# Cleanup of the adaLN megakernel's setup code and semaphore tables, with an explicit weight-split wait on the tensor engine before the layer-0 expert FFN

A Trainium2 kernel in raw Bass, reviewed for correctness before it was run.

## The reference

~~~python
import numpy as np
import jax
import jax.numpy as jnp
def _softmax(x, axis=-1):
    return jax.nn.softmax(x, axis=axis)
def _gelu(x):
    return jax.nn.gelu(x, approximate=True)
def _silu(x):
    return jax.nn.silu(x)
def _sigmoid(x):
    return jax.nn.sigmoid(x)
def _layernorm(x, axis=-1, eps=1e-05):
    m = jnp.mean(x, axis=axis, keepdims=True)
    v = jnp.var(x, axis=axis, keepdims=True)
    return (x - m) / jnp.sqrt(v + eps)
def _scatter_add(tgt, idx, src, axis=0):
    return tgt.at[idx].add(src)
def _segment_sum(src, seg, n):
    return jax.ops.segment_sum(src, seg, n)
kernel_name = 'mk_adaln_d2_jaxref_r8_ec44b1'
def setup_inputs(seed: int=0):
    np.random.seed(seed)
    _w = jnp.asarray
    def _L0_attn_setup():
        import jax, jax.numpy as jnp
        import numpy as np
        B, T, C = (2, 256, 128)
        N_HEAD = 16
        WINDOW = 64
        ROPE_BASE = 10000.0
        def _apply_rotary(x, cos, sin):
            d = x.shape[-1] // 2
            x1, x2 = (x[..., :d], x[..., d:])
            return jnp.concatenate([x1 * cos + x2 * sin, -x1 * sin + x2 * cos], axis=-1)
        key = jax.random.key(seed)
        k1, k2, k3 = jax.random.split(key, 3)
        x = jax.random.normal(k1, (B, T, C), dtype=jnp.float32)
        w_attn = jax.random.normal(k2, (3 * C, C), dtype=jnp.float32) * 0.02
        w_proj = jax.random.normal(k3, (C, C), dtype=jnp.float32) * 0.02
        return {'x': x, 'w_attn': w_attn, 'w_proj': w_proj}
    _L0_attn_in = _L0_attn_setup()
    def _L0_ffn_setup():
        import jax, jax.numpy as jnp
        import numpy as np
        B, S, D = (2, 256, 128)
        M = 256
        E = 8
        TOP_K = 2
        key = jax.random.key(seed)
        ks = jax.random.split(key, 5)
        std = 0.02
        return {'residual': jax.random.normal(ks[0], (B, S, D), jnp.float32), 'W_router': jax.random.normal(ks[1], (D, E), jnp.float32) * std, 'W_gate': jax.random.normal(ks[2], (E, D, M), jnp.float32) * std, 'b_gate': jnp.zeros((E, M), jnp.float32), 'W_up': jax.random.normal(ks[3], (E, D, M), jnp.float32) * std, 'b_up': jnp.zeros((E, M), jnp.float32), 'W_out': jax.random.normal(ks[4], (E, M, D), jnp.float32) * std, 'b_out': jnp.zeros((E, D), jnp.float32)}
    _L0_ffn_in = _L0_ffn_setup()
    _L0_c = _w((lambda *s: np.random.randn(*s).astype(np.float32) * 0.05)(16, 128))
    _L0_wmod = _w((lambda *s: np.random.randn(*s).astype(np.float32) * 0.05)(128, 6 * 128) * 128 ** (-0.5))
    def _L1_attn_setup():
        import jax, jax.numpy as jnp
        import numpy as np
        T, B, E, H = (256, 2, 128, 16)
        D = E // H
        MAX_REL = 16
        def _rel_idx(lq, lk):
            d = jnp.arange(lk)[None, :] - jnp.arange(lq)[:, None]
            return jnp.clip(d, -MAX_REL, MAX_REL) + MAX_REL
        key = jax.random.key(seed)
        ks = jax.random.split(key, 11)
        s = 1.0 / np.sqrt(E)
        inp = {'query': jax.random.normal(ks[0], (T, B, E), dtype=jnp.float32), 'Wq': jax.random.normal(ks[1], (E, E), dtype=jnp.float32) * s, 'bq': jnp.zeros((E,), dtype=jnp.float32), 'Wk': jax.random.normal(ks[2], (E, E), dtype=jnp.float32) * s, 'bk': jnp.zeros((E,), dtype=jnp.float32), 'Wv': jax.random.normal(ks[3], (E, E), dtype=jnp.float32) * s, 'bv': jnp.zeros((E,), dtype=jnp.float32), 'Wo': jax.random.normal(ks[4], (E, E), dtype=jnp.float32) * s, 'bo': jnp.zeros((E,), dtype=jnp.float32), 'rk_table': jax.random.normal(ks[5], (2 * MAX_REL + 1, D), dtype=jnp.float32) * 0.05, 'rv_table': jax.random.normal(ks[6], (2 * MAX_REL + 1, D), dtype=jnp.float32) * 0.05}
        return inp
    _L1_attn_in = _L1_attn_setup()
    def _L1_ffn_setup():
        import jax, jax.numpy as jnp
        import numpy as np
        E = 8
        D = 128
        DO = 128
        R = 64
        H = 32
        B, T = (8, 256)
        key = jax.random.key(seed)
        ks = jax.random.split(key, 12)
        s = lambda k, shape, fan: jax.random.normal(k, shape, jnp.float32) / np.sqrt(fan)
        return {'x': jax.random.normal(ks[0], (B, T, D), jnp.float32), 'W_base': s(ks[1], (D, DO), D), 'b_base': jnp.zeros((DO,), jnp.float32), 'Wd1': s(ks[2], (E, D, H), D), 'bd1': jnp.zeros((E, H), jnp.float32), 'Wd2': s(ks[3], (E, H, D), H), 'bd2': jnp.zeros((E, D), jnp.float32), 'Wa_down': s(ks[4], (E, D, R), D), 'ba_down': jnp.zeros((E, R), jnp.float32), 'Wa_up': s(ks[5], (E, R, DO), R), 'ba_up': jnp.zeros((E, DO), jnp.float32)}
    _L1_ffn_in = _L1_ffn_setup()
    _L1_c = _w((lambda *s: np.random.randn(*s).astype(np.float32) * 0.05)(16, 128))
    _L1_wmod = _w((lambda *s: np.random.randn(*s).astype(np.float32) * 0.05)(128, 6 * 128) * 128 ** (-0.5))
    _d = {'L0_attn_x': _L0_attn_in['x'], 'L0_attn_w_attn': _L0_attn_in['w_attn'], 'L0_attn_w_proj': _L0_attn_in['w_proj'], 'L0_ffn_W_router': _L0_ffn_in['W_router'], 'L0_ffn_W_gate': _L0_ffn_in['W_gate'], 'L0_ffn_b_gate': _L0_ffn_in['b_gate'], 'L0_ffn_W_up': _L0_ffn_in['W_up'], 'L0_ffn_b_up': _L0_ffn_in['b_up'], 'L0_ffn_W_out': _L0_ffn_in['W_out'], 'L0_ffn_b_out': _L0_ffn_in['b_out'], 'L0_c': _L0_c, 'L0_wmod': _L0_wmod, 'L1_attn_Wq': _L1_attn_in['Wq'], 'L1_attn_bq': _L1_attn_in['bq'], 'L1_attn_Wk': _L1_attn_in['Wk'], 'L1_attn_bk': _L1_attn_in['bk'], 'L1_attn_Wv': _L1_attn_in['Wv'], 'L1_attn_bv': _L1_attn_in['bv'], 'L1_attn_Wo': _L1_attn_in['Wo'], 'L1_attn_bo': _L1_attn_in['bo'], 'L1_attn_rk_table': _L1_attn_in['rk_table'], 'L1_attn_rv_table': _L1_attn_in['rv_table'], 'L1_ffn_W_base': _L1_ffn_in['W_base'], 'L1_ffn_b_base': _L1_ffn_in['b_base'], 'L1_ffn_Wd1': _L1_ffn_in['Wd1'], 'L1_ffn_bd1': _L1_ffn_in['bd1'], 'L1_ffn_Wd2': _L1_ffn_in['Wd2'], 'L1_ffn_bd2': _L1_ffn_in['bd2'], 'L1_ffn_Wa_down': _L1_ffn_in['Wa_down'], 'L1_ffn_ba_down': _L1_ffn_in['ba_down'], 'L1_ffn_Wa_up': _L1_ffn_in['Wa_up'], 'L1_ffn_ba_up': _L1_ffn_in['ba_up'], 'L1_c': _L1_c, 'L1_wmod': _L1_wmod}
    _x0 = _d['L0_attn_x']
    _d['L0_attn_x'] = jax.random.normal(jax.random.fold_in(jax.random.key(seed), 1), (16, 256, 128), dtype=_x0.dtype)
    del _x0
    return _d
def reference(L0_attn_x, L0_attn_w_attn, L0_attn_w_proj, L0_ffn_W_router, L0_ffn_W_gate, L0_ffn_b_gate, L0_ffn_W_up, L0_ffn_b_up, L0_ffn_W_out, L0_ffn_b_out, L0_c, L0_wmod, L1_attn_Wq, L1_attn_bq, L1_attn_Wk, L1_attn_bk, L1_attn_Wv, L1_attn_bv, L1_attn_Wo, L1_attn_bo, L1_attn_rk_table, L1_attn_rv_table, L1_ffn_W_base, L1_ffn_b_base, L1_ffn_Wd1, L1_ffn_bd1, L1_ffn_Wd2, L1_ffn_bd2, L1_ffn_Wa_down, L1_ffn_ba_down, L1_ffn_Wa_up, L1_ffn_ba_up, L1_c, L1_wmod):
    def _L0_attn_ref(x, w_attn, w_proj):
        import jax, jax.numpy as jnp
        import numpy as np
        B, T, C = (2, 256, 128)
        N_HEAD = 16
        WINDOW = 64
        ROPE_BASE = 10000.0
        def _apply_rotary(x, cos, sin):
            d = x.shape[-1] // 2
            x1, x2 = (x[..., :d], x[..., d:])
            return jnp.concatenate([x1 * cos + x2 * sin, -x1 * sin + x2 * cos], axis=-1)
        Bb, Tt, Cc = x.shape
        H = N_HEAD
        D = Cc // H
        qkv = x @ w_attn.T
        q, k, v = jnp.split(qkv, 3, axis=2)
        q = q.reshape(Bb, Tt, H, D)
        k = k.reshape(Bb, Tt, H, D)
        v = v.reshape(Bb, Tt, H, D)
        inv_freq = 1.0 / ROPE_BASE ** (jnp.arange(0, D, 2, dtype=jnp.float32) / D)
        freqs = jnp.outer(jnp.arange(Tt, dtype=jnp.float32), inv_freq)
        cos = jnp.cos(freqs)[None, :, None, :]
        sin = jnp.sin(freqs)[None, :, None, :]
        q = _apply_rotary(q, cos, sin)
        k = _apply_rotary(k, cos, sin)
        pos = jnp.arange(Tt)
        diff = pos[:, None] - pos[None, :]
        mask = (diff >= 0) & (diff <= WINDOW)
        scale = 1.0 / jnp.sqrt(jnp.asarray(D, dtype=q.dtype))
        scores = jnp.einsum('bqhd,bkhd->bhqk', q, k) * scale
        scores = jnp.where(mask[None, None, :, :], scores, jnp.asarray(-1e+30, scores.dtype))
        attn = jax.nn.softmax(scores, axis=-1)
        y = jnp.einsum('bhqk,bkhd->bqhd', attn, v).reshape(Bb, Tt, Cc)
        return y @ w_proj.T
    def _L0_ffn_ref(residual, W_router, W_gate, b_gate, W_up, b_up, W_out, b_out):
        import jax, jax.numpy as jnp
        import numpy as np
        B, S, D = (2, 256, 128)
        M = 256
        E = 8
        TOP_K = 2
        router_logits = jnp.einsum('bsd,de->bse', residual, W_router)
        router_probs = jax.nn.softmax(router_logits, axis=-1)
        top_k_probs, top_k_idx = jax.lax.top_k(router_probs, TOP_K)
        top_k_probs = top_k_probs / (jnp.sum(top_k_probs, -1, keepdims=True) + 1e-08)
        one_hot = jax.nn.one_hot(top_k_idx, E, dtype=residual.dtype)
        expert_weights = jnp.einsum('bsk,bske->bse', top_k_probs, one_hot)
        gate = jax.nn.silu(jnp.einsum('bsd,edm->ebsm', residual, W_gate) + b_gate[:, None, None, :])
        up = jnp.einsum('bsd,edm->ebsm', residual, W_up) + b_up[:, None, None, :]
        hidden = gate * up
        expert_out = jnp.einsum('ebsm,emd->ebsd', hidden, W_out) + b_out[:, None, None, :]
        output = jnp.einsum('bse,ebsd->bsd', expert_weights, expert_out)
        return output
    def _L1_attn_ref(query, Wq, bq, Wk, bk, Wv, bv, Wo, bo, rk_table, rv_table):
        import jax, jax.numpy as jnp
        import numpy as np
        T, B, E, H = (256, 2, 128, 16)
        D = E // H
        MAX_REL = 16
        def _rel_idx(lq, lk):
            d = jnp.arange(lk)[None, :] - jnp.arange(lq)[:, None]
            return jnp.clip(d, -MAX_REL, MAX_REL) + MAX_REL
        t, b, e = query.shape
        scale = D ** (-0.5)
        q = (query @ Wq.T + bq) * scale
        k = query @ Wk.T + bk
        v = query @ Wv.T + bv
        q = q.reshape(t, b * H, D).transpose(1, 0, 2)
        k = k.reshape(t, b * H, D).transpose(1, 0, 2)
        v = v.reshape(t, b * H, D).transpose(1, 0, 2)
        scores = jnp.einsum('ntd,nsd->nts', q, k)
        rk = rk_table[_rel_idx(t, t)]
        scores = scores + jnp.einsum('ntd,tsd->nts', q, rk)
        probs = jax.nn.softmax(scores, axis=-1)
        rv = rv_table[_rel_idx(t, t)]
        attn = jnp.einsum('nts,nsd->ntd', probs, v) + jnp.einsum('nts,tsd->ntd', probs, rv)
        attn = attn.transpose(1, 0, 2).reshape(t, b, e)
        return attn @ Wo.T + bo
    def _L1_ffn_ref(x, W_base, b_base, Wd1, bd1, Wd2, bd2, Wa_down, ba_down, Wa_up, ba_up):
        import jax, jax.numpy as jnp
        import numpy as np
        E = 8
        D = 128
        DO = 128
        R = 64
        H = 32
        B, T = (8, 256)
        base = jnp.einsum('btd,do->bto', x, W_base) + b_base
        h = jax.nn.relu(jnp.einsum('btd,edh->ebth', x, Wd1) + bd1[:, None, None, :])
        recon = jnp.einsum('ebth,ehd->ebtd', h, Wd2) + bd2[:, None, None, :]
        losses = jnp.mean((recon - x[None]) ** 2, axis=(2, 3))
        idx = jnp.argmin(losses, axis=0)
        a = jax.nn.relu(jnp.einsum('btd,bdr->btr', x, Wa_down[idx]) + ba_down[idx][:, None, :])
        adapter_out = jnp.einsum('btr,bro->bto', a, Wa_up[idx]) + ba_up[idx][:, None, :]
        return base + adapter_out
    x = L0_attn_x
    mod = (_silu(L0_c) @ L0_wmod).reshape(L0_c.shape[0], 6, 1, -1)
    sa, ca, ga, sb, cb, gb = (mod[:, 0], mod[:, 1], mod[:, 2], mod[:, 3], mod[:, 4], mod[:, 5])
    ga = (2 * (ga >= 0) - 1) * jnp.maximum(jnp.abs(ga), 0.25)
    gb = (2 * (gb >= 0) - 1) * jnp.maximum(jnp.abs(gb), 0.25)
    h = _layernorm(x, axis=-1) * (1 + ca) + sa
    x = x + ga * _L0_attn_ref(h, L0_attn_w_attn, L0_attn_w_proj)
    h = _layernorm(x, axis=-1) * (1 + cb) + sb
    x = x + gb * _L0_ffn_ref(h, L0_ffn_W_router, L0_ffn_W_gate, L0_ffn_b_gate, L0_ffn_W_up, L0_ffn_b_up, L0_ffn_W_out, L0_ffn_b_out)
    mod = (_silu(L1_c) @ L1_wmod).reshape(L1_c.shape[0], 6, 1, -1)
    sa, ca, ga, sb, cb, gb = (mod[:, 0], mod[:, 1], mod[:, 2], mod[:, 3], mod[:, 4], mod[:, 5])
    ga = (2 * (ga >= 0) - 1) * jnp.maximum(jnp.abs(ga), 0.25)
    gb = (2 * (gb >= 0) - 1) * jnp.maximum(jnp.abs(gb), 0.25)
    h = _layernorm(x, axis=-1) * (1 + ca) + sa
    x = x + ga * _L1_attn_ref(h, L1_attn_Wq, L1_attn_bq, L1_attn_Wk, L1_attn_bk, L1_attn_Wv, L1_attn_bv, L1_attn_Wo, L1_attn_bo, L1_attn_rk_table, L1_attn_rv_table)
    h = _layernorm(x, axis=-1) * (1 + cb) + sb
    x = x + gb * _L1_ffn_ref(h, L1_ffn_W_base, L1_ffn_b_base, L1_ffn_Wd1, L1_ffn_bd1, L1_ffn_Wd2, L1_ffn_bd2, L1_ffn_Wa_down, L1_ffn_ba_down, L1_ffn_Wa_up, L1_ffn_ba_up)
    return x
_drawn_inputs = setup_inputs
def setup_inputs(seed=0):
    import zlib
    import numpy as np
    out = dict(_drawn_inputs(seed))
    spreads = {'L0_ffn_b_gate': (0.0, 0.8),
     'L0_ffn_b_up': (0.0, 0.8),
     'L0_ffn_b_out': (0.0, 0.725),
     'L1_attn_bq': (0.0, 0.8),
     'L1_attn_bk': (0.0, 2.0),
     'L1_attn_bv': (0.0, 0.1),
     'L1_attn_bo': (0.0, 0.567),
     'L1_ffn_b_base': (0.0, 0.352),
     'L1_ffn_bd1': (0.0, 0.1),
     'L1_ffn_bd2': (0.0, 0.1),
     'L1_ffn_ba_down': (0.0, 0.436),
     'L1_ffn_ba_up': (0.0, 0.336)}
    factors = {'L0_attn_w_attn': 8.0,
     'L0_attn_w_proj': 8.0,
     'L0_ffn_W_router': 3.567,
     'L0_ffn_W_gate': 8.0,
     'L0_ffn_W_up': 8.0,
     'L0_ffn_W_out': 8.0,
     'L1_attn_rk_table': 8.0,
     'L1_attn_rv_table': 8.0}
    for name, (base, spread) in spreads.items():
        noise = np.random.default_rng([zlib.crc32(name.encode()), seed]).standard_normal(out[name].shape)
        drawn = base * np.exp(spread * noise) if base else spread * noise
        out[name] = jnp.asarray(drawn.astype(out[name].dtype))
    for name, factor in factors.items():
        out[name] = (out[name] * factor).astype(out[name].dtype)
    return out
~~~

## The kernel before

This version passed the check below.

Parts that the change does not touch are left out, as marked.

~~~python
from contextlib import ExitStack
import numpy as np
import concourse.bass as bass
from concourse import mybir
F32 = mybir.dt.float32
F32R = mybir.dt.float32r
BF16 = mybir.dt.bfloat16
ALU = mybir.AluOpType
ACT = mybir.ActivationFunctionType
AX = mybir.AxisListType
NB, T, C = 16, 256, 128
P = 128
NHALF = T // P
H, D = 16, 8
WINDOW = 64
QB = 32
NQB = T // QB
WIN = WINDOW + QB
HG = 4
HPG = H // HG
E0, M = 8, 256
MT = M // P
MAXREL = 16
E1, HD1, R = 8, 32, 64
EPS = 1e-5
NEG = -1e30
def shape_constants():
# ... lines 28 to 48 left out
    return {
        "const_rope": rope, "const_masks": masks, "const_window": win.reshape(P, -1),
        "const_eye": eye, "const_pick": pick.reshape(P, -1),
        "const_order": np.tile((E0 - np.arange(E0, dtype=f))[None], (P, 1)),
    }
def build(nc, a, out):
    with ExitStack() as ctx:
        def sb(name, shape, dt=F32, until=ctx):
            return until.enter_context(nc.sbuf_tensor(name, shape, dt))
        def sem(name):
            return ctx.enter_context(nc.semaphore(name))
        x = sb("x", [P, NB, NHALF, C])
        eye = sb("eye", [P, P])
        masks = sb("masks", [P, 2 * HG])
        order = sb("order", [P, E0])
        c_t = sb("c_t", [P, 2, NB])
        silu_c = sb("silu_c", [P, 2, NB])
        w_mod = sb("w_mod", [P, 2, 6, C])
        mod = sb("mod", [P, 2, 4, NB])
        gates = sb("gates", [P, NB, 2, C])
        gate_sign = sb("gate_sign", [NB, 2, 2 * C])
        gate_size = sb("gate_size", [NB, 2, 2 * C])
        gate_rows = sb("gate_rows", [P, 2, 2 * C])
        stats = sb("stats", [P, NB, NHALF, 6])
        ln_sum = sb("ln_sum", [P, NB, NHALF])
        ln_dif = sb("ln_dif", [P, NB, NHALF])
        ln_dev = sb("ln_dev", [P, NB, NHALF])
        var_eps = sb("var_eps", [P, NB, NHALF])
        mean = sb("mean", [P, NB, NHALF])
        minus_half = sb("minus_half", [P, NB, NHALF])
        rstd = sb("rstd", [P, NB, NHALF])
        xn = sb("xn", [P, NHALF, C])
        po = ctx.enter_context(nc.psum_tensor("po", [P, 1024], F32))
        ps = [ctx.enter_context(nc.psum_tensor(f"ps{i}", [P, 512], F32)) for i in range(6)]
        ones_row = [P, 1]
        x_in = sem("x_in")
        small_in = sem("small_in")
        eye_in = sem("eye_in")
        l0_in = sem("l0_in")
        gu_in = sem("gu_in")
        all_in = sem("all_in")
        silu_done = sem("silu_done")
        mod_psum = sem("mod_psum")
        mod_done = sem("mod_done")
        rows_zero = sem("rows_zero")
        rows_psum = sem("rows_psum")
        row_sizes = sem("row_sizes")
        row_signs = sem("row_signs")
        rows_done = sem("rows_done")
        gates_psum = sem("gates_psum")
        gates_kept = sem("gates_kept")
        const_done = sem("const_done")
        st_done = sem("st_done")
        ln_steps = sem("ln_steps")
        ln_var = sem("ln_var")
        ln_rstd = sem("ln_rstd")
        def token_variances(dve, n):
            nc.vector.tensor_tensor(ln_sum[:], stats[:, :, :, 1], stats[:, :, :, 4], ALU.add)
            nc.vector.tensor_tensor(ln_dif[:], stats[:, :, :, 1], stats[:, :, :, 4], ALU.subtract)
            nc.vector.tensor_tensor(ln_dev[:], stats[:, :, :, 2], stats[:, :, :, 5], ALU.add).then_inc(ln_steps, 1)
            dve.wait_ge(ln_steps, 3 * n + 1)
            nc.vector.tensor_scalar(mean[:], ln_sum[:], 0.5, None, ALU.mult)
            nc.vector.tensor_tensor(ln_dif[:], ln_dif[:], ln_dif[:], ALU.mult).then_inc(ln_steps, 1)
            dve.wait_ge(ln_steps, 3 * n + 2)
            nc.vector.tensor_scalar(ln_dif[:], ln_dif[:], 0.25, EPS, ALU.mult, ALU.add).then_inc(ln_steps, 1)
# ... lines 114 to 218 left out
                nc.vector.scalar_tensor_tensor(out=gate_rows[0:NB], in0=gate_size[:], scalar=0.5, in1=gate_sign[:],
                                               op0=ALU.max, op1=ALU.mult).then_inc(rows_done, 1)
                dve.wait_ge(l0_in, 16 * 7)
                nc.vector.tensor_copy(window_bf[:].rearrange("p v q -> p (v q)"), window_f[:])
                nc.vector.tensor_copy(pick_bf[:], pick_f[:]).then_inc(const_done, 1)
                dve.wait_ge(x_in, 64)
                for b in range(NB):
                    for h in range(NHALF):
                        last = nc.vector.bn_stats(stats[:, b, h, :], x[:, b, h, :])
                last.then_inc(st_done, 1)
                dve.wait_ge(st_done, 1)
                token_variances(dve, 0)
        phase = ExitStack()
        h_t = sb("h_t", [P, WINDOW + T], until=phase)
        rope_c = sb("rope_c", [P, 512], until=phase)
        rope_s = sb("rope_s", [P, 512], until=phase)
        qk = sb("qk", [P, 512], until=phase)
        q_m = sb("q_m", [P, 2, NQB, HPG, QB], until=phase)
        k_m = sb("k_m", [P, 2, HG, WINDOW + T], until=phase)
        v_win = sb("v_win", [WIN, 2, NQB, C], until=phase)
        negmax = sb("negmax", [P, NQB, HG], until=phase)
        esum = sb("esum", [P, NQB, HG], until=phase)
        rsum = sb("rsum", [P, NQB, HG], until=phase)
        p_exp = sb("p_exp", [P, 2, HG, WIN], until=phase)
        p_nrm = sb("p_nrm", [P, 2, HG, WIN], until=phase)
        p_t = sb("p_t", [WIN, 2, HG * P], until=phase)
        y_t = sb("y_t", [P, 2, T], until=phase)
        upd = sb("upd", [P, NHALF, C], until=phase)
        ACT_QB = (0, 2, 5, 7)
        s0 = {n: sem("a0_" + n) for n in (
            "pads", "w_hi", "w_lo", "xn", "x_t", "h_t", "qk_psum", "v_psum", "v_sb", "rope_mul", "rope", "masked", "scores", "negmax",
            "exp", "rsum", "p_nrm", "p_t_psum", "p_t_dve", "p_t_act", "pv", "y_part", "y", "proj", "upd", "x1", "st")}
        def p_t_ready(eng, b, qb):
            if qb in ACT_QB:
                eng.wait_ge(s0["p_t_act"], len(ACT_QB) * b + ACT_QB.index(qb) + 1)
            else:
                before = sum(q in ACT_QB for q in range(qb))
                eng.wait_ge(s0["p_t_dve"], (NQB - len(ACT_QB)) * b + qb - before + 1)
        def entries(eng, entry):
            entry(0, 0, False, True)
            with eng.Fori(0, NB // 2 - 1) as pair:
                entry(2 * pair + 1, 1, True, True)
                entry(2 * pair + 2, 0, True, True)
            entry(NB - 1, 1, True, False)
        def near(b, buf, qb):
            if qb < 0:
                return b - 1, qb + NQB, 1 - buf
            if qb >= NQB:
                return b + 1, qb - NQB, 1 - buf
            return b, qb, buf
        with nc.Block() as block:
            @block.tensor
            def _(pe):
                def to_channels(b, first=False):
                    if not first:
                        pe.wait_ge(s0["v_sb"], 2 * b)
                    pe.wait_ge(s0["xn"], b + 1)
                    for h in range(NHALF):
                        last = nc.tensor.transpose(ps[1][:, h * P:(h + 1) * P], xn[:, h, :], eye[:])
                    last.then_inc(s0["x_t"], 1)
                def project_qk(b):
                    pe.wait_ge(s0["h_t"], b + 1)
                    for j in range(4):
                        last = nc.tensor.matmul(ps[j // 2][:, (j % 2) * T:(j % 2 + 1) * T], w_qkv0[:, j, :],
                                                h_t[:, WINDOW:], start=True, stop=True)
                    last.then_inc(s0["qk_psum"], 1)
                def project_v(b):
                    pe.wait_ge(s0["rope_mul"], b + 1)
                    for qb in range(NQB):
                        last = nc.tensor.matmul(ps[qb // 4][0:WIN, (qb % 4) * C:(qb % 4 + 1) * C],
                                                h_t[:, qb * QB:qb * QB + WIN], w_qkv0[:, 4, :], start=True, stop=True)
                    last.then_inc(s0["v_psum"], 1)
                def scores(b, qb, buf, free=False):
                    if not free:
                        pe.wait_ge(s0["exp"], NQB * b + qb - 1)
                    if qb == 0:
                        pe.wait_ge(s0["masked"], b + 1)
                    pst = ps[2 + qb % 2][:, 0:HG * WIN]
                    nc.tensor.matmul(pst, window_bf[:, min(qb, 2), :], pick_bf[:], start=True, stop=False)
                    nc.tensor.matmul(pst, q_m[:, buf, qb, :, :].rearrange("p h q -> p (h q)"),
                                     k_m[:, buf, :, qb * QB:qb * QB + WIN], start=False,
                                     stop=True).then_inc(s0["scores"], 1)
                def turn(b, qb, buf):
                    pe.wait_ge(s0["p_nrm"], NQB * b + qb + 1)
# ... lines 303 to 306 left out
                def attend(b, qb, buf, first=False):
                    if qb == 0:
                        pe.wait_ge(s0["v_sb"], 2 * b + 2)
                    if qb % (NQB // 2) == 0 and not first:
                        pe.wait_ge(s0["y"], 2 * b - 1 + qb // (NQB // 2))
# ... lines 312 to 323 left out
                def entry(b, buf, former, has_next):
                    for qb in range(NQB):
# ... lines 326 to 333 left out
                        if qb == 2 and has_next:
                            if former:
                                pe.wait_ge(s0["upd"], b)
                            project_qk(b + 1)
                        if qb == 4 and has_next:
                            project_v(b + 1)
                        if qb == 6 and former:
                            if has_next:
                                pe.wait_ge(s0["v_sb"], 2 * b + 4)
                            finish(b - 1, 1 - buf)
                pe.wait_ge(s0["pads"], 1)
                to_channels(0, first=True)
                project_qk(0)
# ... lines 347 to 355 left out
            def _(act):
                def modulate(b):
                    act.wait_ge(s0["x_t"], b + 1)
                    nc.scalar.activation(h_t[:, WINDOW:], ps[1][:, 0:T], ACT.Identity, scale=mod[:, 0, 1, bass.ds(b, 1)],
                                         bias=mod[:, 0, 0, bass.ds(b, 1)]).then_inc(s0["h_t"], 1)
                def values(b, buf):
                    act.wait_ge(s0["v_psum"], b + 1)
                    for i in range(2):
                        nc.scalar.copy(v_win[:, buf, 4 * i:4 * i + 4, :].rearrange("p q c -> p (q c)"),
                                       ps[i][0:WIN, :]).then_inc(s0["v_sb"], 1)
                def from_psum(b, qb, buf, free=False):
                    act.wait_ge(s0["p_t_psum"], NQB * b + qb + 1)
# ... lines 368 to 370 left out
                def entry(b, buf, former, has_next):
                    for qb in range(NQB):
                        act.wait_ge(s0["negmax"], NQB * b + qb + 1)
                        if former or qb >= 2:
                            act.wait_ge(s0["p_nrm"], NQB * b + qb - 1)
# ... lines 376 to 409 left out
            def _(dve):
# ... lines 411 to 425 left out
                def mask_keys(b, buf):
                    for g in range(HG):
                        last = nc.vector.tensor_scalar(k_m[:, buf, g, WINDOW:], qk[:, T:], masks[:, HG + g:HG + g + 1],
                                                       None, ALU.mult)
                    last.then_inc(s0["masked"], 1)
                def heads_out(b, buf, half):
                    n = NQB // 2
# ... lines 433 to 441 left out
                def gate_update(b):
                    dve.wait_ge(s0["proj"], b + 1)
                    nc.vector.tensor_tensor(upd[:], ps[0][:, 0:T].rearrange("p (h c) -> p h c", h=NHALF),
                                            gates[:, bass.ds(b, 1), 0, :].to_broadcast([P, NHALF, C]),
                                            ALU.mult).then_inc(s0["upd"], 1)
                def add_update(b):
                    dve.wait_ge(s0["upd"], b + 2)
                    nc.vector.tensor_tensor(x[:, b], x[:, b], upd[:], ALU.add).then_inc(s0["x1"], 1)
                def statistics(b):
                    for h in range(NHALF):
                        last = nc.vector.bn_stats(stats[:, b, h, :], x[:, b, h, :])
                    last.then_inc(s0["st"], 1)
                def upper_weights(b):
                    dve.wait_ge(gu_in, 16)
                    nc.vector.tensor_copy(w_gu_hi[:, :, bass.ds(P * b, P)],
                                          w_gu[:, :, bass.ds(P * b, P)]).then_inc(s0["w_hi"], 1)
                def lower_weights(b):
                    dve.wait_ge(s0["w_hi"], b + 1)
                    nc.vector.tensor_tensor(w_gu_lo[:, :, bass.ds(P * b, P)], w_gu[:, :, bass.ds(P * b, P)],
                                            w_gu_hi[:, :, bass.ds(P * b, P)].bitcast(F32),
                                            ALU.subtract).then_inc(s0["w_lo"], 1)
                def maximum(b, qb, buf):
                    dve.wait_ge(s0["scores"], NQB * b + qb + 1)
                    nc.vector.tensor_reduce(negmax[:, qb, :],
                                            ps[2 + qb % 2][:, 0:HG * WIN].rearrange("p (g k) -> p g k", g=HG),
                                            AX.X, ALU.max, negate=True).then_inc(s0["negmax"], 1)
                def from_psum(b, qb, buf, free=False):
                    dve.wait_ge(s0["p_t_psum"], NQB * b + qb + 1)
# ... lines 470 to 472 left out
                def entry(b, buf, former, has_next):
                    for qb in range(NQB):
# ... lines 475 to 502 left out
                        if qb == 7 and former:
                            dve.wait_ge(s0["x1"], b)
                            statistics(b - 1)
                nc.vector.memset(h_t[:, 0:WINDOW], 0.0).then_inc(s0["upd"], 1)
                for buf in range(2):
                    last = nc.vector.memset(k_m[:, buf, :, 0:WINDOW], 0.0)
                last.then_inc(s0["pads"], 1)
                dve.wait_ge(ln_rstd, 1)
                normalise(0)
# ... lines 512 to 521 left out
                statistics(NB - 1)
                dve.wait_ge(s0["st"], NB)
                token_variances(dve, 1)
        phase.close()
        phase = ExitStack()
        CH = 4
        NCH = NB * NHALF // CH
        xn4 = sb("xn4", [P, CH, C], until=phase)
        h4 = sb("h4", [P, 2, CH * P], until=phase)
        h_hi = sb("h_hi", [P, 2, CH * P], F32R, until=phase)
        h_lo = sb("h_lo", [P, 2, CH * P], F32R, until=phase)
        logit_max = sb("logit_max", [P, CH], until=phase)
        prob = sb("prob", [P, CH, E0], until=phase)
        prob_sum = sb("prob_sum", [P, CH], until=phase)
        hit = sb("hit", [P, CH, E0], until=phase)
        rank = sb("rank", [P, CH, E0], until=phase)
        rank_max = sb("rank_max", [P, CH], until=phase)
        first = sb("first", [P, CH, E0], until=phase)
        second = sb("second", [P, CH, E0], until=phase)
        left = sb("left", [P, CH, E0], until=phase)
        top = sb("top", [P, 2, CH], until=phase)
        top_sum = sb("top_sum", [P, CH], until=phase)
        w_exp = sb("w_exp", [P, 2, P], until=phase)
        w_exp_t = sb("w_exp_t", [P, P], until=phase)
        act_g = sb("act_g", [P, 2, CH * P], until=phase)
        hid = sb("hid", [P, 2, MT, CH * P], until=phase)
        acc = sb("acc", [P, 2, CH, C], until=phase)
        ROUTE_LINKS = 21
        NK = E0 * MT
        s1 = {n: sem("e0_" + n) for n in (
            "zero", "chain", "xn", "x_t", "h", "h_hi", "h_lo", "logits", "route", "prob", "w", "w_t_psum", "w_t", "bias", "acc0", "gate_up", "silu",
            "hid", "out", "acc", "upd", "x2", "st")}
        def chunks(eng, chunk):
            chunk(0, 0, False, True)
            with eng.Fori(0, NCH // 2 - 1) as pair:
                chunk(2 * pair + 1, 1, True, True)
                chunk(2 * pair + 2, 0, True, True)
            chunk(NCH - 1, 1, True, False)
        with nc.Block() as block:
            @block.sync
            def _(sp):
                sp.wait_ge(all_in, 16 * (4 + len(l1)))
            @block.tensor
            def _(pe):
                def turn(c):
                    pe.wait_ge(s1["xn"], c + 1)
                    for t in range(CH):
                        last = nc.tensor.transpose(ps[0][:, t * P:(t + 1) * P], xn4[:, t, :], eye[:])
                    last.then_inc(s1["x_t"], 1)
                def logits(c, buf):
                    pe.wait_ge(s1["h"], 2 * c + 2)
                    for t in range(CH):
                        last = nc.tensor.matmul(ps[1][:, t * E0:(t + 1) * E0], h4[:, buf, t * P:(t + 1) * P], w_router[:],
                                                start=True, stop=True)
                    last.then_inc(s1["logits"], 1)
                def down(c, e, former):
                    pe.wait_ge(s1["hid"], NK * c + MT * (e + 1))
                    if former or e >= 2:
                        pe.wait_ge(s1["acc"], E0 * c + e - 1)
                    for t in range(CH):
                        for m in range(MT):
                            last = nc.tensor.matmul(po[:, (e % 2) * 512 + t * C:(e % 2) * 512 + (t + 1) * C],
# ... lines 584 to 586 left out
                def chunk(c, buf, former, has_next):
                    def gate_up(k):
                        if former or k >= 2:
                            pe.wait_ge(s1["hid"], NK * c + k - 1)
                        if k == 0:
                            pe.wait_ge(s1["h_lo"], c + 1)
                        for j in range(2):
                            bank, w = ps[2 + 2 * j + k % 2], slice(k * P, (k + 1) * P)
                            nc.tensor.matmul(bank[:], w_gu_hi[:, j, w], h_hi[:, buf, :], start=True, stop=False)
                            nc.tensor.matmul(bank[:], w_gu_lo[:, j, w], h_hi[:, buf, :], start=False, stop=False)
                            last = nc.tensor.matmul(bank[:], w_gu_hi[:, j, w], h_lo[:, buf, :], start=False, stop=True)
                        last.then_inc(s1["gate_up"], 1)
                    for e in range(E0):
                        for m in range(MT):
                            gate_up(MT * e + m)
                        if e == (0 if former else 1):
                            pe.wait_ge(s1["w"], c + 1)
                            nc.tensor.transpose(ps[1][:, 0:P], w_exp[:, buf, :], eye[:]).then_inc(s1["w_t_psum"], 1)
                        if e == 1:
                            pe.wait_ge(s1["w_t"], c + 1)
                            for t in range(CH):
                                last = nc.tensor.matmul(ps[0][:, t * C:(t + 1) * C], w_exp_t[:], b_out[:, t, :],
                                                        start=True, stop=True)
                            last.then_inc(s1["bias"], 1)
                        if e == 3 and has_next:
                            pe.wait_ge(s1["acc0"], c + 1)
                            turn(c + 1)
                        if e == 5 and has_next:
                            logits(c + 1, 1 - buf)
                        if e >= 1:
                            down(c, e - 1, former)
                        elif former:
                            down(c - 1, E0 - 1, True)
                pe.wait_ge(all_in, 16 * (4 + len(l1)))
                turn(0)
                logits(0, 0)
                chunks(pe, chunk)
                down(NCH - 1, E0 - 1, True)
            @block.scalar
            def _(act):
                def modulate(c, buf):
                    act.wait_ge(s1["x_t"], c + 1)
                    for j in range(2):
                        b = 2 * c + j
                        nc.scalar.activation(h4[:, buf, j * T:(j + 1) * T], ps[0][:, j * T:(j + 1) * T], ACT.Identity,
                                             scale=mod[:, 0, 3, bass.ds(b, 1)],
                                             bias=mod[:, 0, 2, bass.ds(b, 1)]).then_inc(s1["h"], 1)
                def exponentials(c):
                    act.wait_ge(s1["route"], c + 1)
                    nc.scalar.activation(prob[:], hit[:], ACT.Exp).then_inc(s1["prob"], 1)
                def chunk(c, buf, former, has_next):
                    for k in range(NK):
                        act.wait_ge(s1["gate_up"], NK * c + k + 1)
                        nc.scalar.activation(act_g[:, k % 2, :], ps[2 + k % 2][:], ACT.Silu,
                                             bias=b_gu[:, 0, k:k + 1]).then_inc(s1["silu"], 1)
                        if k == 3:
                            act.wait_ge(s1["bias"], c + 1)
                            nc.scalar.copy(acc[:, buf].rearrange("p t c -> p (t c)"), ps[0][:]).then_inc(s1["acc0"], 1)
                        if k == 7 and has_next:
                            modulate(c + 1, 1 - buf)
                        if k == 12 and has_next:
                            exponentials(c + 1)
                modulate(0, 0)
                exponentials(0)
                chunks(act, chunk)
            @block.vector
            def _(dve):
                wide = lambda v: v.unsqueeze(2).to_broadcast([P, CH, E0])
                def normalise(c):
                    for t in range(CH):
                        b = 2 * c + t // 2
                        last = nc.vector.tensor_scalar(xn4[:, t, :], x[:, b, t % 2, :], mean[:, b, t % 2:t % 2 + 1],
                                                       rstd[:, b, t % 2:t % 2 + 1], ALU.subtract, ALU.mult)
                    last.then_inc(s1["xn"], 1)
                def upper_tokens(c, buf):
                    dve.wait_ge(s1["h"], 2 * c + 2)
                    nc.vector.tensor_copy(h_hi[:, buf, :], h4[:, buf, :]).then_inc(s1["h_hi"], 1)
                def logits_below_maximum(c):
                    link = ROUTE_LINKS * c
                    dve.wait_ge(s1["logits"], c + 1)
                    lg = ps[1][:, 0:CH * E0].rearrange("p (t e) -> p t e", e=E0)
                    nc.vector.tensor_reduce(logit_max[:], lg, AX.X, ALU.max).then_inc(s1["chain"], 1)
                    dve.wait_ge(s1["chain"], link + 1)
                    nc.vector.tensor_tensor(hit[:], lg, wide(logit_max[:]), ALU.subtract).then_inc(s1["route"], 1)
                def probabilities(c):
                    link = ROUTE_LINKS * c
                    dve.wait_ge(s1["prob"], c + 1)
                    nc.vector.tensor_reduce(prob_sum[:], prob[:], AX.X, ALU.add).then_inc(s1["chain"], 1)
                    dve.wait_ge(s1["chain"], link + 2)
                    nc.vector.reciprocal(prob_sum[:], prob_sum[:]).then_inc(s1["chain"], 1)
                    dve.wait_ge(s1["chain"], link + 3)
                    nc.vector.tensor_tensor(prob[:], prob[:], wide(prob_sum[:]), ALU.mult).then_inc(s1["chain"], 1)
                def largest(c, j, src, mark):
                    link = ROUTE_LINKS * c + 4 + 6 * j
# ... lines 681 to 712 left out
                def accumulate(c, buf, e):
                    if e == 0:
                        dve.wait_ge(s1["acc0"], c + 1)
                    else:
                        dve.wait_ge(s1["acc"], E0 * c + e)
                    dve.wait_ge(s1["out"], E0 * c + e + 1)
                    for t in range(CH):
                        last = nc.vector.scalar_tensor_tensor(
                            out=acc[:, buf, t, :], in0=po[:, (e % 2) * 512 + t * C:(e % 2) * 512 + (t + 1) * C],
                            scalar=w_exp[:, buf, t * E0 + e:t * E0 + e + 1], in1=acc[:, buf, t, :], op0=ALU.mult,
                            op1=ALU.add)
                    last.then_inc(s1["acc"], 1)
                def gate(c, buf):
                    dve.wait_ge(s1["acc"], E0 * (c + 1))
                    for j in range(2):
                        last = nc.vector.tensor_tensor(acc[:, buf, 2 * j:2 * j + 2, :], acc[:, buf, 2 * j:2 * j + 2, :],
                                                       gates[:, bass.ds(2 * c + j, 1), 1, :].to_broadcast([P, 2, C]),
                                                       ALU.mult)
                    last.then_inc(s1["upd"], 1)
                def add_update(c, buf):
                    dve.wait_ge(s1["upd"], c + 1)
                    xc = x[:, bass.ds(2 * c, 2), :, :].rearrange("p b h c -> p (b h) c")
                    nc.vector.tensor_tensor(xc, xc, acc[:, buf], ALU.add).then_inc(s1["x2"], 1)
                def statistics(c):
                    dve.wait_ge(s1["x2"], c + 1)
                    dve.wait_ge(const_done, 1)
                    for t in range(CH):
                        last = nc.vector.bn_stats(stats[:, 2 * c + t // 2, t % 2, :], x[:, 2 * c + t // 2, t % 2, :])
                    last.then_inc(s1["st"], 1)
                def chunk(c, buf, former, has_next):
                    def hidden(k):
                        if former or k // MT >= 2:
                            dve.wait_ge(s1["out"], E0 * c + k // MT - 1)
                        dve.wait_ge(s1["silu"], NK * c + k + 1)
                        nc.vector.scalar_tensor_tensor(out=hid[:, k // MT % 2, k % MT, :], in0=ps[4 + k % 2][:],
                                                       scalar=b_gu[:, 1, k:k + 1], in1=act_g[:, k % 2, :],
                                                       op0=ALU.add, op1=ALU.mult).then_inc(s1["hid"], 1)
                    for k in range(NK):
                        hidden(k)
# ... lines 752 to 764 left out
                        if has_next:
# ... lines 766 to 778 left out
                            if k == 15:
                                expert_weights(c + 1, 1 - buf)
                nc.vector.memset(w_exp[:], 0.0).then_inc(s1["zero"], 1)
                dve.wait_ge(s1["zero"], 1)
                dve.wait_ge(ln_rstd, 3)
                normalise(0)
# ... lines 785 to 796 left out
                statistics(NCH - 1)
                dve.wait_ge(s1["st"], NCH)
                token_variances(dve, 2)
            @block.gpsimd
            def _(pool):
                def lower_tokens(c, buf, former, has_next):
                    pool.wait_ge(s1["h_hi"], c + 1)
                    nc.gpsimd.tensor_tensor(h_lo[:, buf, :], h4[:, buf, :], h_hi[:, buf, :].bitcast(F32),
                                            ALU.subtract).then_inc(s1["h_lo"], 1)
                token_scales(pool, 1)
                chunks(pool, lower_tokens)
# ... lines 808 to 814 left out
        AHEAD = 2
# ... lines 816 to 830 left out
        POOL_HEADS = 5
# ... lines 832 to 865 left out
        def at(half, t):
            return t + NB * half
        def query_slot(half, t):
            return t if half == 0 else NB + t if isinstance(t, int) and t < AHEAD else t - AHEAD
        def former(eng, signal, n):
            if not isinstance(n, int) or n > 0:
                eng.wait_ge(s2[signal], n)
        def turned(half):
            return (ps[4] if half == 0 else po)[:, 0:P]
        def query_bank(half):
            return (ps[2] if half == 0 else po)[:, P:2 * P]
        def qkv_bank(half, buf):
            return ps[5][:, 0:3 * C] if half == 0 and buf == 1 else po[:, 512:512 + 3 * C]
        with nc.Block() as block:
            @block.tensor
            def _(pe):
                def load(half, t, buf):
                    m = at(half, t)
                    former(pe, "h" if half == 0 else "q_t", m)
                    pe.wait_ge(s2["xn"], m + 1)
                    nc.tensor.transpose(turned(half), xn1[:, buf, :], eye[:]).then_inc(s2["x_t"], 1)
                def project(half, t, buf, meanwhile=None):
                    m = at(half, t)
                    banks = 2 if half == 0 else 1
                    former(pe, "q_t", m)
                    pe.wait_ge(s2["h"], m + 1)
                    nc.tensor.matmul(query_bank(half), l1["w_qkv1"][:, 0:C], h1t[:, buf, :], start=True,
                                     stop=True).then_inc(s2["q_psum"], 1)
                    former(pe, "qkv", m + 1 - banks)
                    bank = qkv_bank(half, buf)
                    nc.tensor.matmul(bank, h1t[:, buf, :], l1["w_qkv1"][:], start=True, stop=True).then_inc(s2["qkv_psum"], 1)
                    if meanwhile is not None:
                        load(*meanwhile)
                def dots(half, t, buf):
                    n = at(half, t)
                    pe.wait_ge(s2["prod_s"], n + 1)
                    for d in range(D):
                        if d == D - 1:
                            pe.wait_ge(s2["q_one"], n + 1)
                        nc.tensor.matmul(ps[buf][:, 0:H * NB], eye[:], prod_s[:, buf, d, :, :].rearrange("p h s -> p (h s)"),
                                         start=(d == 0), stop=False)
                    last = nc.tensor.matmul(ps[buf][:, 0:H * NB], q1_t[:, buf, :], rk[:, :, bass.ds(MAXREL - t, NB)],
                                            start=False, stop=True)
                    last.then_inc(s2["dots"], 1)
                def turn_exp(half, t, buf):
                    n = at(half, t)
                    pe.wait_ge(s2["exp"], n + 1)
                    for j in range(2):
                        last = nc.tensor.transpose(ps[2][:, j * P:(j + 1) * P],
                                                   e1[:, buf, 8 * j:8 * j + 8, :].rearrange("p h s -> p (h s)"), eye[:])
                    last.then_inc(s2["e_t_psum"], 1)
                def relative_values(half, t):
                    n = at(half, t)
                    pe.wait_ge(s2["e_t"], n + 1)
                    for j in range(2):
                        last = nc.tensor.matmul(ps[3][:, j * 64:(j + 1) * 64], e1_t[:, j * P:(j + 1) * P],
                                                l1["rv"][:, bass.ds(t, 1), :, :], start=True, stop=True)
                    last.then_inc(s2["rv"], 1)
                def turn_att(half, t):
                    n = at(half, t)
                    pe.wait_ge(s2["att"], n + 1)
                    nc.tensor.transpose(ps[4][:, 0:P], att[:], eye[:]).then_inc(s2["att_t_psum"], 1)
                def out_projection(half, t):
# ... lines 929 to 931 left out
                    nc.tensor.matmul(ps[5][:, 0:C], eye[:], l1["b_o1"][:], start=True, stop=False)
                    nc.tensor.matmul(ps[5][:, 0:C], att_t[:], l1["w_o1"][:], start=False, stop=True).then_inc(s2["proj"], 1)
                def step(half, t, buf, one, two, ahead):
                    if ahead is not None:
# ... lines 936 to 960 left out
            def _(act):
                def load(half, t, buf):
                    m = at(half, t)
                    act.wait_ge(s2["x_t"], m + 1)
                    former(act, "qkv_psum", m - 1)
                    nc.scalar.activation(h1t[:, buf, :], turned(half), ACT.Identity, scale=mod[:, 1, 1, bass.ds(t, 1)],
                                         bias=mod[:, 1, 0, bass.ds(t, 1)]).then_inc(s2["h"], 1)
                def queries(half, t, buf):
                    nc.scalar.activation(q_all[:, query_slot(half, t), :], query_bank(half), ACT.Identity,
                                         bias=l1["b_q1"][:]).then_inc(s2["q_t"], 1)
                def keep_query(half, t, buf):
                    n = at(half, t)
# ... lines 973 to 1167 left out
        NP = E1 // 2
        diff = sb("diff", [P, NP, 2, T], until=phase)
        WIDE = (0, 2)
        POOL_R = 24
# ... lines 1172 to 1453 left out
def kernel(**inputs):
# ... lines 1455 to 1459 left out
    aps = {k[3:]: nc.dram_tensor(k, v.shape, mybir.dt.from_np(v.dtype), kind="ExternalInput").ap() for k, v in arrays.items()}
    out = nc.dram_tensor("x_out", (NB, T, C), F32, kind="ExternalOutput").ap()
# ... lines 1462 to 1465 left out
~~~

## The change

The layer-0 expert matmuls read gate and up weights split into an upper and a lower float32r part, which the vector engine prepares slice by slice during the attention phase. The revision makes the tensor engine wait for all sixteen slices before it starts the FFN, so that the dependency stands in the code next to its consumer. The rest is tidying: a name with no remaining use is dropped, and two semaphore name lists and one long matmul call are wrapped. The arithmetic and the schedule are meant to stay the same.

~~~diff
--- before.py
+++ after.py
@@ -79,9 +79,8 @@
         rstd = sb("rstd", [P, NB, NHALF])
         xn = sb("xn", [P, NHALF, C])
         po = ctx.enter_context(nc.psum_tensor("po", [P, 1024], F32))
         ps = [ctx.enter_context(nc.psum_tensor(f"ps{i}", [P, 512], F32)) for i in range(6)]
-        ones_row = [P, 1]
         x_in = sem("x_in")
         small_in = sem("small_in")
         eye_in = sem("eye_in")
         l0_in = sem("l0_in")
@@ -245,9 +244,10 @@
         y_t = sb("y_t", [P, 2, T], until=phase)
         upd = sb("upd", [P, NHALF, C], until=phase)
         ACT_QB = (0, 2, 5, 7)
         s0 = {n: sem("a0_" + n) for n in (
-            "pads", "w_hi", "w_lo", "xn", "x_t", "h_t", "qk_psum", "v_psum", "v_sb", "rope_mul", "rope", "masked", "scores", "negmax",
+            "pads", "w_hi", "w_lo", "xn", "x_t", "h_t", "qk_psum", "v_psum", "v_sb", "rope_mul", "rope", "masked", "scores",
+            "negmax",
             "exp", "rsum", "p_nrm", "p_t_psum", "p_t_dve", "p_t_act", "pv", "y_part", "y", "proj", "upd", "x1", "st")}
         def p_t_ready(eng, b, qb):
             if qb in ACT_QB:
                 eng.wait_ge(s0["p_t_act"], len(ACT_QB) * b + ACT_QB.index(qb) + 1)
@@ -548,10 +548,10 @@
         acc = sb("acc", [P, 2, CH, C], until=phase)
         ROUTE_LINKS = 21
         NK = E0 * MT
         s1 = {n: sem("e0_" + n) for n in (
-            "zero", "chain", "xn", "x_t", "h", "h_hi", "h_lo", "logits", "route", "prob", "w", "w_t_psum", "w_t", "bias", "acc0", "gate_up", "silu",
-            "hid", "out", "acc", "upd", "x2", "st")}
+            "zero", "chain", "xn", "x_t", "h", "h_hi", "h_lo", "logits", "route", "prob", "w", "w_t_psum", "w_t", "bias",
+            "acc0", "gate_up", "silu", "hid", "out", "acc", "upd", "x2", "st")}
         def chunks(eng, chunk):
             chunk(0, 0, False, True)
             with eng.Fori(0, NCH // 2 - 1) as pair:
                 chunk(2 * pair + 1, 1, True, True)
@@ -617,8 +617,9 @@
                             down(c, e - 1, former)
                         elif former:
                             down(c - 1, E0 - 1, True)
                 pe.wait_ge(all_in, 16 * (4 + len(l1)))
+                pe.wait_ge(s0["w_lo"], NB)
                 turn(0)
                 logits(0, 0)
                 chunks(pe, chunk)
                 down(NCH - 1, E0 - 1, True)
@@ -892,9 +893,10 @@
                     nc.tensor.matmul(query_bank(half), l1["w_qkv1"][:, 0:C], h1t[:, buf, :], start=True,
                                      stop=True).then_inc(s2["q_psum"], 1)
                     former(pe, "qkv", m + 1 - banks)
                     bank = qkv_bank(half, buf)
-                    nc.tensor.matmul(bank, h1t[:, buf, :], l1["w_qkv1"][:], start=True, stop=True).then_inc(s2["qkv_psum"], 1)
+                    nc.tensor.matmul(bank, h1t[:, buf, :], l1["w_qkv1"][:], start=True,
+                                     stop=True).then_inc(s2["qkv_psum"], 1)
                     if meanwhile is not None:
                         load(*meanwhile)
                 def dots(half, t, buf):
                     n = at(half, t)
~~~

## The check

The check is the build for the chip, then a run in the instruction-level simulator with its race detector on. The run must end, and the outputs must be finite and agree with the reference within bounds. The ways it can end:

A. it passes
B. a data race: two accesses to the same memory (SBUF, PSUM or DRAM) that nothing orders, a PSUM bank conflict among them
C. a semaphore race: a wait that different increments can meet, or an increment or clear that is not ordered with a wait and can change what the wait sees
D. deadlock or hang: instructions wait on each other for ever, whether the build finds the cycle, the simulator stops, or the run times out
E. NaN or inf turns up in an output or on the way
F. wrong values: finite, but they differ from the reference by more than the check allows
G. a read of memory that was never written or still holds another tile's data, or an access out of bounds
H. the build refuses the kernel: no space, an operand or instruction that the hardware rules do not allow, or a check of the builder such as low-precision accumulation
I. the chip stops the program with an error

## The review, before the run

The only executable addition is `pe.wait_ge(s0["w_lo"], NB)`, placed before `turn(0)` in the FFN block. A wait cannot remove an ordering. The main risk is therefore that it is never satisfied, or that its semaphore is no longer valid there.

**Count of `w_lo`.** The visible increment is in `lower_weights(b)`, one per call, on a slice of width `P` at `P * b`. The weights are `E0 * M` = 8 * 256 = 2048 columns per projection, and 2048 / 128 = 16 = `NB`. `gate_up(k)` reads `w_gu_lo[:, j, w]` for k = 0..15, so all 16 slices are read. The earlier version passed with unwritten memory filled with NaN, so all 16 must be written. The only writer shown is `lower_weights`, giving at least 16 increments.

The trips agree. `entries` runs b = 0, then pairs (1,2) to (13,14) over `Fori(0, 7)`, then 15, which is 16 in all. The call sites are in lines left out. If one call were guarded by `has_next` or `former` without a make-up call, the count would be 15 and PE would hang, but slice coverage excludes that.

**Cycle.** `lower_weights` depends on `w_hi`, which depends on `upper_weights` and `gu_in`, a load semaphore. No part of that chain needs FFN work from PE. All of PE's attention work precedes the new wait in its stream, so DVE can finish attention without anything behind the wait. No cycle arises.

**Semaphore lifetime.** `sem` enters `ctx`, not `phase`, so `phase.close()` does not release `w_lo`. Counts persist between blocks: the FFN block already waits on `ln_rstd` at 3 and on `const_done` at 1, which build on earlier blocks. `s0` is not rebound in the code shown before this use; the FFN dictionary is `s1`.

**Semaphore race.** The shown increments come from one engine in program order. Each `lower_weights` waits for its own `w_hi`. The target is the final count, so no subset of increments can meet it early. No clear appears.

**What the wait orders.** `lower_weights(b)` waits for `w_hi >= b + 1` before it reads `w_gu_hi`. Sixteen `w_lo` increments therefore imply that both parts are complete, and one wait covers both matmul operands. The Trainium skill's VectorE page says that same-engine order does not make a read after a write safe, and the existing `w_hi` wait provides for that.

**PSUM and SBUF reuse.** `turn(0)` writes `ps[0]`, which attention used for projection and which `gate_update` read. The new wait can only delay that write. `po`, `h4`, `xn4`, `h_hi` and `h_lo` keep their waits and buffer parity.

**Renamed or lost semaphores.** The `s0` tuple has the same names in the same order, with `"negmax"` on its own line and a comma before it, so no two strings are joined. The `s1` tuple runs `"bias", "acc0", "gate_up", "silu", "hid"` with every comma present. The number of semaphores is unchanged.

**The wrapped matmul.** The QKV call keeps `start=True, stop=True` and `.then_inc(s2["qkv_psum"], 1)`. The instruction is the same.

**The dropped name.** `ones_row = [P, 1]` was a Python list and allocated nothing, so the SBUF layout does not move. No shown line uses it. A use in an omitted line would raise a NameError at build.

**Numerics, shapes and dtypes.** No operand changes, so the earlier result carries over.

The place that deserves the least trust is the pair of facts that the omitted lines hold: the call sites of `lower_weights`, and the absence of any other use of `ones_row`. The first is closed by slice coverage. The second rests on the visible code only.

A 95%, B 0.5%, C 0.7%, D 1.5%, E 0.2%, F 0.4%, G 0.3%, H 1.2%, I 0.2%

Forecast: A.

## The result

The version passed the check.

## Which parts matter

Each of these was run through the same check:

- the change without its part at lines 249 to 249 (from `"pads", "w_hi", "w_lo", "xn", "x_t", "h_t", "qk_psum", "v_psum", "v_sb`) of the kernel before: passed the check
- the change without its part at lines 552 to 553 (from `"zero", "chain", "xn", "x_t", "h", "h_hi", "h_lo", "logits", "route", `) of the kernel before: passed the check
- the change without its part at lines 896 to 896 (from `nc.tensor.matmul(bank, h1t[:, buf, :], l1["w_qkv1"][:], start=True, st`) of the kernel before: passed the check

## Why

The result and the runs decide most of this. The kernel before had neither the wait nor the other edits, and it passed. The full change passed, and so did the change with each of its three line wraps taken back. The wraps are therefore neutral under the check. No run took back the wait alone or the removed name alone.

**The new wait can be met.** `pe.wait_ge(s0["w_lo"], NB)` needs 16. Each `lower_weights(b)` adds 1 with `.then_inc(s0["w_lo"], 1)` and writes one slice of width `P` at `P * b`. The weights have `E0 * M` = 2048 columns, which is 16 slices. `entries` makes 1 + 7 * 2 + 1 = 16 trips. The call sites are in lines left out, but the run ended, so the count did reach 16. `NB + 1` would have asked for 17 and, with 16 increments, left PE waiting for ever (not run).

**There is no cycle.** In code order the holder is first: `lower_weights` is DVE work of the attention block. The waiter is later: PE at the head of the FFN block, before `turn(0)`. The waiter waits for the holder. The holder waits on `w_hi`, which DVE itself increments, and the conversion behind it waits on `gu_in`. Attention work on DVE also needs PE, but only PE work that stands before the new wait. The same wait put ahead of PE's attention work could have closed a cycle, depending on where `lower_weights` is called (not run).

**The semaphore is still the right one.** `sem` enters `ctx`, so `phase.close()` does not release it. `s0` keeps its entries while the FFN uses `s1`. Writing `s1["w_lo"]` would have been a missing key when the kernel is built, since `s1` has no such name (not run).

**The wait covers both operands.** `lower_weights(b)` waits for `s0["w_hi"]` to reach `b + 1` before it reads `w_gu_hi`. Sixteen increments of `w_lo` therefore say that both `w_gu_hi` and `w_gu_lo` are written.

**The earlier pass did not depend on it.** The kernel before passed with the race detector on. One path is visible: the first `gate_up` waits on `s1["h_lo"]`, `lower_tokens` on the pool engine waits on `s1["h_hi"]`, and DVE increments that in `upper_tokens`, after its attention work in code order. Whether the detector counted this path, an ordering at the block boundary or something in the lines left out is not shown.

**The name tuples are intact.** A lost comma at the new line break between `"scores",` and `"negmax",` would have joined two strings, and `s0["scores"]` would have failed as a missing key (not run). The commas are there in both tuples.

**The rest is inert.** `ones_row` was a Python list and allocated nothing; the pass shows that no line that ran still used it. The wrapped matmul has the same operands, flags and increment. No address, operand or value changed, so the numbers carry over.

## On a chip

Nothing shown was run on a chip, so the pass says nothing about timing there. The Trainium skill's VectorE page reports that consecutive Vector instructions are not safe for a read after a write without a semaphore. The code waits on `w_hi` between the two halves of the split and on `w_lo` before the matmuls, which covers this split and no other part of the kernel.

## The review in hindsight

The forecast of A was right. The step that decided it was pairing the wait value with its increments: 2048 / 128 = 16 slices, 16 trips of `entries`, and one increment per `lower_weights`. Together with "All of PE's attention work precedes the new wait in its stream", that closed the hang, which was the main risk of this added wait. The comma check on both tuples closed the other likely slip, and the review said openly that call sites and further uses of `ones_row` lay in lines left out.

One gap is real but small. The review used the pass of the kernel before for slice coverage and for the numbers, but did not say that this pass came without the wait, and so that the order was already there as far as the check can see. Following `h_lo` back through `h_hi` to DVE would have shown a likely path for it.

## What to carry to other kernels

When a change adds a wait, check at least these things: that the increments over all loop trips reach the value, that no other set of increments can meet it early, that nothing the increments need stands behind the wait on the waiting engine, and that the semaphore still lives at that point. If the version without the wait passed with the race detector on, a pass with the wait shows that the wait does no harm in that check; it does not show whether the wait was needed. When a list of names is wrapped, read the comma at each new line break.
